# A change to a kernel

A Trainium2 kernel in raw Bass. Each change is traced through the code before it is run; then its result is given, and at the end why.

## The inputs

From the reference program:

~~~python
kernel_name = 'mk_vit_tower_cls_d2_tok_img256_r4_68784e'
~~~

The reference program's inputs, by name, type and shape:

~~~text
x: float32 [128, 1, 96, 96]
cls_tok: float32 [1, 1, 64]
L0_tok_W: float32 [7, 64]
L0_tok_b: float32 [64]
L0_attn_base_phases: float32 [2048, 64]
L0_attn_Wk1: float32 [64, 64]
L0_attn_bk1: float32 [64]
L0_attn_Wk2: float32 [64, 32]
L0_attn_bk2: float32 [32]
L0_attn_Wq1: float32 [64, 64]
L0_attn_bq1: float32 [64]
L0_attn_Wq2: float32 [64, 32]
L0_attn_bq2: float32 [32]
L0_attn_Wvc: float32 [64, 64]
L0_attn_bvc: float32 [64]
L0_attn_Wvp: float32 [64, 64]
L0_attn_bvp: float32 [64]
L0_attn_Wg1: float32 [64, 16]
L0_attn_bg1: float32 [16]
L0_attn_Wg2: float32 [16, 2]
L0_attn_bg2: float32 [2]
L0_attn_ln_g: float32 [64]
L0_attn_ln_b: float32 [64]
L0_attn_Wo: float32 [64, 64]
L0_attn_bo: float32 [64]
L0_ffn_Wg: float32 [8, 64]
L0_ffn_bg: float32 [8]
L0_ffn_W1: float32 [8, 256, 64]
L0_ffn_b1: float32 [8, 256]
L0_ffn_W2: float32 [8, 64, 256]
L0_ffn_b2: float32 [8, 64]
L1_attn_nu_log: float32 [64]
L1_attn_theta_log: float32 [64]
L1_attn_gamma_log: float32 [64]
L1_attn_B_re: float32 [64, 64]
L1_attn_B_im: float32 [64, 64]
L1_attn_C_re: float32 [64, 64]
L1_attn_C_im: float32 [64, 64]
L1_ffn_ln1_w: float32 [64]
L1_ffn_ln2_w: float32 [64]
L1_ffn_wq: float32 [64, 64]
L1_ffn_wk: float32 [32, 64]
L1_ffn_wv: float32 [32, 64]
L1_ffn_wo: float32 [64, 64]
L1_ffn_router_w: float32 [8, 64]
L1_ffn_w1: float32 [8, 170, 64]
L1_ffn_w2: float32 [8, 64, 170]
L1_ffn_w3: float32 [8, 170, 64]
~~~

## The kernel

This version passes the check below. Parts that the changes do not touch are left out, as marked.

~~~python
import numpy as np
import concourse.bass as bass
from concourse import mybir
from contextlib import ExitStack
F32 = mybir.dt.float32
F32R = mybir.dt.float32r
ALU = mybir.AluOpType
ACT = mybir.ActivationFunctionType
AX = mybir.AxisListType
B = 128
D = 64
L = 65
T = 5
NT = L // T
TOK = T * B
HALF = TOK // 2
E = 8
BG = 8
NBG = B // BG
# ... lines 20 to 30 left out
class Room:
    def __init__(self, nc, ctx, phase):
        self.nc, self.ctx, self.phase, self.mine = nc, ctx, phase, []
        ctx.callback(self.hand_back)
    def sb(self, name, shape, dt=F32):
        return self.ctx.enter_context(self.nc.sbuf_tensor(f"{self.phase}_{name}", shape, dt))
    def ps(self, name, rows, cols):
        banks = -(-cols // 512)
        return self.ctx.enter_context(self.nc.psum_tensor(f"{self.phase}_{name}", [rows, banks * 512], F32))
    def sems(self, names):
        new = [self.nc.alloc_semaphore(f"{self.phase}_{n}") for n in names.split()]
        self.mine += new
        return new
# ... lines 44 to 46 left out
class Chain:
    def __init__(self, eng, sem):
        self.eng, self.sem, self.total, self.k, self.i, self.per = eng, sem, 0, 0, 0, 0
# ... lines 50 to 78 left out
def rstd_step(pool, stats, minus_half, rstd_asked, rstd_ready, n):
    pool.wait_ge(rstd_asked, n)
    pool.tensor_tensor(stats[:, 2, :], stats[:, 1, :], minus_half[:, 0:T], ALU.pow).then_inc(rstd_ready, 1)
# ... lines 82 to 89 left out
NH, HD = 4, 16
EARLY = dict(rowsT=32, ident=B, tokW=512, tokb=512, cls=D, wkq1=128, wkq2=128, bkq2=2, wg1=16, wg2=32, bg2=2, bo0=D, wvc=D,
             wvp=128, phase=L, wo0=128, lng=1, lnb=1, stack2=D, quarter=1, half_pi=1,
             feat_sign=1, sin_scale=1, sin_bias=1, causal0=L, pos_norm=L, descend=T * E)
MIDDLE = dict(up0=CH0 * SPLIT, down0=2 * E * D, gate0=E, gbias0=E, b1=CH0, b2=E // 2)
LATE = dict(up1=2 * CH1 * SPLIT, down1=2 * E * D, gate1=E, ln1=1, ln2=1,
# ... lines 96 to 98 left out
    out, at = {}, 0
# ... lines 100 to 103 left out
def tokenizer(nc, x, dram_early, dram_middle, dram_late, early, middle, late, h, minus_half, nT, late_in):
# ... lines 105 to 108 left out
    ec, _ = columns(EARLY)
    with ExitStack() as ctx:
        def sb(name, shape, dt=F32):
            return ctx.enter_context(nc.sbuf_tensor(name, shape, dt))
        def sem(name):
            return ctx.enter_context(nc.semaphore(name))
# ... lines 115 to 129 left out
        with nc.Block() as block:
# ... lines 131 to 137 left out
            def _(pool):
                pool.memset(minus_half[:, :], -0.5).then_inc(half_set, 1)
                pool.wait_ge(half_set, 1)
                pool.memset(nT[D:, :], 1.0).then_inc(ones, 1)
                pool.wait_ge(early_in, 16)
                pool.dma_start(middle[:, :], dram_middle).then_inc(late_in, 16)
                pool.dma_start(late[:, :], dram_late).then_inc(late_in, 16)
# ... lines 145 to 182 left out
            def _(act):
# ... lines 184 to 188 left out
                for half in range(2):
                    act.wait_ge(cols_mm, half + 1)
                    act.copy(Z[:, half * 512:(half + 1) * 512], psZ[:, half * 512:(half + 1) * 512]).then_inc(cols_out, 1)
            @block.vector
            def _(dve):
# ... lines 194 to 198 left out
                dve.tensor_copy(h[:, 0, :], early[:, ec["cls"]]).then_inc(cls_out, 1)
                for i in range(GRID):
                    dve.wait_ge(tok_mm, i + 1)
                    dve.tensor_tensor(h[:, 1 + GRID * i:1 + GRID * (i + 1), :].rearrange("p j d -> p (j d)"),
                                      psH[i % 2][:, :], early[:, ec["tokb"]], ALU.add).then_inc(tok_out, 1)
# ... lines 204 to 211 left out
        sb = Room(nc, ctx, "attention0").sb
# ... lines 213 to 220 left out
def project0(nc, early, c, h, n_all, minus_half, nT, phi, gate_diff):
    NG = 16
    with ExitStack() as ctx:
        room = Room(nc, ctx, "project0")
        sb, ps = room.sb, room.ps
# ... lines 226 to 233 left out
        (step, cen_set, sq_set, rstd_asked, rstd, n_set, T_mm, nT_set, A_mm, tanh1_set, B_mm, tanh2_set,
         phi_set, G_mm, gate_p_set, gate_set, gate_w_set, first_set, table) = room.sems(
# ... lines 236 to 239 left out
        with nc.Block() as block:
            @block.gpsimd
            def _(pool):
                pool.memset(first[:, 0:1], 0.0).then_inc(first_set, 1)
# ... lines 244 to 301 left out
            def _(act):
# ... lines 303 to 306 left out
                def keep_norm(g):
                    act.wait_ge(T_mm, g + 1)
                    act.copy(at(nT, g)[0:D, :], psT[:, 0:TOK]).then_inc(nT_set, 1)
# ... lines 310 to 319 left out
                act.wait_ge(first_set, 1)
# ... lines 321 to 334 left out
            def _(pe):
# ... lines 336 to 354 left out
                def second_layer(g):
# ... lines 356 to 358 left out
                    for half in range(2):
                        for x in range(2):
                            rows = slice(D * x, D * x + D)
# ... lines 362 to 383 left out
def content0(nc, early, c, h, n_all, nT, phi, gate_diff, gates, cs, cs_diag):
    HB = BG // 2
    with ExitStack() as ctx:
        room = Room(nc, ctx, "content0")
        sb, ps = room.sb, room.ps
        kf, qf = ([sb(f"{name}_feat{k}", [128, HB, L]) for k in range(2)] for name in ("key", "query"))
        nTb = sb("nT_batches", [128, BG, L])
        val, score = sb("values", [128, BG, D]), sb("scores", [128, BG, L])
        ang, turns = sb("ang", [128, L]), sb("turns", [128, L])
        cs_norm, th = sb("cs_norm", [128, L]), sb("gate_tanh", [B, L])
        psV, psS, psO = ps("psV", L, BG * D), ps("psS", L, 1024), [ps(f"psO{k}", 128, HB * L) for k in range(2)]
        psV = psV[:, :].rearrange("s (b d) -> s b d", d=D)
        psS = psS[:, :].rearrange("s (k n) -> s k n", k=2)
        (c_blank, c_step, c_feat, c_nTb, c_V, c_val, c_S, c_score, c_O, c_out, c_ang, c_cs, c_tanh, c_tab, moved_set, added) = room.sems(
# ... lines 398 to 400 left out
        with nc.Block() as block:
            @block.gpsimd
            def _(pool):
                pool.memset(val[64:, :, :], 0.0).then_inc(c_blank, 1)
                pool.memset(score[64:, :, :], 0.0).then_inc(c_blank, 1)
                pool.wait_ge(c_blank, 2)
                for g in range(NT):
                    need(pool, added, g)
                    tokens = slice(g * T, (g + 1) * T)
                    pool.tensor_tensor(n_all[:, tokens, :], n_all[:, tokens, :],
                                       early[:, c["bo0"]].unsqueeze(1).to_broadcast([B, T, D]), ALU.add).then_inc(moved_set, 1)
# ... lines 412 to 415 left out
            def _(act):
# ... lines 417 to 422 left out
                def values(i):
                    act.wait_ge(c_V, i + 1)
                    need(act, c_O, i)
                    act.copy(val[0:L, :, :], psV[:, :, :]).then_inc(c_val, 1)
# ... lines 427 to 437 left out
            def _(pe):
                def values(i):
# ... lines 440 to 444 left out
                def scores(i):
                    pe.wait_ge(c_feat, i * 2 + 2)
                    need(pe, c_score, i * 2)
                    for j in range(HB):
                        for half in range(2):
                            rows = slice(D * half, D * half + D)
# ... lines 451 to 472 left out
            def _(dve):
# ... lines 474 to 481 left out
                def turn_back(k):
# ... lines 483 to 486 left out
                    dve.tensor_tensor(cs_diag[:, tokens, :], early[:, c["stack2"]].unsqueeze(1).to_broadcast([128, T, D]),
                                      cs_norm[:, tokens].unsqueeze(2).to_broadcast([128, T, D]), ALU.mult).then_inc(c_tab, 1)
# ... lines 489 to 500 left out
                def keep_outputs(i):
                    dve.wait_ge(c_O, i + 1)
                    dve.tensor_copy(group(0, i).rearrange("p t b -> p b t"),
                                    psO[i % 2][:, 0:HB * L].rearrange("s (b t) -> s b t", t=L)).then_inc(c_out, 1)
# ... lines 505 to 517 left out
def combine0(nc, early, c, h, nT, phi, gates, cs, cs_diag, late_in):
    W = 8
    TILES = [(0, 1)] + [(1 + W * k, W) for k in range((L - 1) // W)]
    N = len(TILES)
    with ExitStack() as ctx:
        room = Room(nc, ctx, "combine0")
        sb, ps = room.sb, room.ps
# ... lines 525 to 534 left out
        (step, half_set, P_mm, z_set, Q_mm, C_mm, con_set, pos_set, mix_set, cen_set, sq_set, rstd_asked, rstd, normed_set,
         N_mm, NT_set, W_mm, added) = room.sems(
            "step half_set P_mm z_set Q_mm C_mm con_set pos_set mix_set cen_set sq_set rstd_asked rstd normed_set "
            "N_mm NT_set W_mm added")
        ident = early[:, c["ident"]]
        def over(x, n):
            return x[:, 0:n].unsqueeze(2).to_broadcast([B, n, D])
        with nc.Block() as block:
# ... lines 543 to 551 left out
            def _(dve):
                chain = Chain(dve, step)
                def sums(g):
                    t0, n = TILES[g]
                    dve.wait_ge(P_mm, g + 1)
                    need(dve, Q_mm, g - 1)
                    before = z[(g - 1) % 2][:, TILES[g - 1][1] - 1, :] if g else None
                    for k in range(n):
                        values, turn = psP[:, k * B:(k + 1) * B], cs[:, t0 + k:t0 + k + 1]
# ... lines 561 to 609 left out
            def _(act):
# ... lines 611 to 624 left out
                def turned(g):
# ... lines 626 to 628 left out
                    rows, pairs = (slice(0, D), 1) if n == 1 else (slice(0, 128), n // 2)
                    act.activation(normedT[g % 2][rows, 0:pairs, :].rearrange("p k b -> p (k b)"), psN[rows, 0:pairs * B],
                                   ACT.Identity, bias=early[rows, c["lnb"]], scale=early[rows, c["lng"]]).then_inc(NT_set, 1)
# ... lines 632 to 648 left out
            def _(pe):
                def position_values(g):
# ... lines 651 to 656 left out
                    last.then_inc(P_mm, 1)
                def contents(g):
                    t0, n = TILES[g]
                    need(pe, con_set, g)
                    for k in range(n):
                        for half in range(2):
                            rows = slice(D * half, D * half + D)
# ... lines 664 to 713 left out
    for at, (values, place, top) in enumerate(((val, first, m1), (left, second, m2))):
        over = lambda x: x.unsqueeze(2).to_broadcast([B, T, E])
        yield from chain.spread(dve.tensor_reduce(top, values, axis=AX.X, op=ALU.max))
# ... lines 717 to 735 left out
def moe(nc, layer, late, early, src, resid, out, minus_half, ahead=None):
    c, ec = columns(LATE if layer else MIDDLE)[0], columns(EARLY)[0]
    up_cols, down_cols, gate_cols = (c[f"{k}{layer}"] for k in ("up", "down", "gate"))
    NUP = up_cols.stop - up_cols.start
    PAIRS = E // 2
# ... lines 741 to 746 left out
    col_of, piece_ends, at = {}, [], 0
# ... lines 748 to 778 left out
    with ExitStack() as ctx:
        room = Room(nc, ctx, f"moe{layer}")
        sb, ps = room.sb, room.ps
# ... lines 782 to 801 left out
        (step, w_hi_set, w_lo_set, rstd_asked, rstd, n_set, hi_set, lo_set, T_mm, nTr_set, L_mm,
         L_read, exp_asked, exp_set, routed, up_mm, gate_mm, hid_act, hid_dve, down_mm, y_out, out_mm, scaled_set,
         summed, added, stored, pool_step, act_taken, last_sum, silu_table) = room.sems(
# ... lines 805 to 807 left out
        if ahead:
            (exps, ang_set, trig_set, tg_set, part_set, lam_set, in_set, carry_mm, out_set, into_mm, into_set, through_mm,
             through_set, zeros) = room.sems("exps ang_set trig_set tg_set part_set lam_set in_set carry_mm out_set into_mm "
                                             "into_set through_mm through_set zeros")
            psO, psI, W = psU[3], psY_both, 2 * D
            lc = columns(LATE)[0]
            powers = early[:, ec["descend"]][:, E - T:E]
        ident = early[:, ec["ident"]]
# ... lines 816 to 847 left out
        with nc.Block() as block:
# ... lines 849 to 896 left out
            def _(act):
                scale = late[:, c["ln2"]] if layer == 1 else 1.0
                def high_weights(p):
                    if p == GATE:
                        act.activation(w_gate[:, 0:E], late[:, gate_cols], ACT.Copy, scale=scale).then_inc(w_hi_set, 1)
                    else:
                        begin, end = piece_begins[p], piece_ends[p]
                        cols = slice(up_cols.start + begin, up_cols.start + end)
                        act.activation(w_hi[:, begin:end], late[:, cols], ACT.Copy, scale=scale).then_inc(w_hi_set, 1)
                def high_parts(g):
                    act.wait_ge(n_set, g + 1)
                    need(act, T_mm, g * len(TURNS))
                    act.copy(split[:, :, 0:D].bitcast(F32R), nrm[:, :, :]).then_inc(hi_set, 1)
                def keep_transposed(g, slot, part):
# ... lines 911 to 913 left out
                    act.copy(nTr[slot][:, t0 * B:t1 * B], psM[:, 0:(t1 - t0) * B]).then_inc(nTr_set, 1)
                def exponentials(g):
                    act.wait_ge(exp_asked, g + 1)
                    if layer == 0:
                        act.activation(tiny["ex"][:, :], tiny["diff"][:, :], ACT.Exp).then_inc(exp_set, 1)
                    else:
                        act.activation(small["prob"][:, :, :], small["d"][:, :, :], ACT.Tanh, scale=0.5).then_inc(exp_set, 1)
# ... lines 921 to 930 left out
                def evict(g, u):
# ... lines 932 to 937 left out
                    elif not on_dve[u]:
# ... lines 939 to 941 left out
                        act.activation(hid[hid_of[u]][:, :], psU[u % 4][:, 0:HALF], ACT.Relu,
                                       bias=late[:, c["b1"]][:, k:k + 1]).then_inc(hid_act, 1)
# ... lines 944 to 964 left out
                def tables_ahead():
                    act.wait_ge(carry_mm, 1)
                    act.activation(ahead.out_w[:, D:], psO[:, 0:T * D], ACT.Copy, scale=ahead.w[:, lc["c_sign"]]).then_inc(out_set, 1)
                    act.wait_ge(into_mm, 1)
                    act.copy(ahead.into[:, 0:2 * W], psI[:, 0:2 * W]).then_inc(into_set, 1)
                    act.copy(ahead.into[D:, 2 * W:], psI[D:, 2 * W:3 * W]).then_inc(into_set, 1)
                    act.wait_ge(through_mm, 1)
                    act.copy(ahead.through[0:D, :], psO[0:D, 0:T * D]).then_inc(through_set, 1)
                    act.copy(ahead.through[D:, D:], psO[D:, 0:(T - 1) * D]).then_inc(through_set, 1)
                    act.copy(ahead.last_through[D:, :], psO[D:, 0:D]).then_inc(through_set, 1)
# ... lines 975 to 1021 left out
            def _(dve):
# ... lines 1023 to 1052 left out
                def ask_routing(g):
                    dve.wait_ge(L_mm, g + 1)
                    dve.tensor_reduce(S["val"], logits_ps, axis=AX.X, op=ALU.add).then_inc(L_read, 1)
# ... lines 1056 to 1058 left out
                        yield from chain.spread(dve.tensor_tensor(S["val"], S["val"],
                                                                  late[:, c["gbias0"]].unsqueeze(1).to_broadcast([B, T, E]), ALU.add))
# ... lines 1061 to 1097 left out
                def end_routing(g):
                    dst = weights[:, bass.ds(g * T, T), :]
                    if layer == 0:
                        dve.wait_ge(exp_set, g + 1)
# ... lines 1102 to 1107 left out
                    else:
# ... lines 1109 to 1118 left out
                        dve.wait_ge(exp_set, g + 1)
                        yield from chain.spread(dve.tensor_scalar(S["val"], S["prob"], -1.0, 1.0, ALU.mult, ALU.add))
                        yield from chain.spread(dve.reciprocal(S["eq"], S["val"]))
                        yield from chain.spread(dve.scalar_tensor_tensor(S["val"], S["prob"], 1.0, S["eq"], ALU.add, ALU.mult))
# ... lines 1123 to 1173 left out
                def low_weights(p):
# ... lines 1175 to 1181 left out
                    if layer == 0:
                        dve.tensor_tensor(dst, late[:, src_cols], high.bitcast(F32), ALU.subtract).then_inc(w_lo_set, 1)
# ... lines 1184 to 1208 left out
            def _(pe):
# ... lines 1210 to 1277 left out
                def entry_weights_ahead():
                    for k, rows, at in ((4, 0, 0), (3, D, 0), (2, 0, W), (1, D, W), (0, D, 2 * W)):
                        last = pe.matmul(psI[rows:rows + D, at:at + W], ahead.in_w[:, :], ahead.lam[:, T - k, :] if k else ident,
                                         start=True, stop=True)
                    last.then_inc(into_mm, 1)
                def through_weights_ahead():
                    pe.wait_ge(out_set, 2)
                    for rows in (0, D):
                        last = pe.matmul(psO[rows:rows + D, 0:T * D], ahead.in_w[:, :], ahead.out_w[:, 0:T * D], start=True, stop=True)
# ... lines 1287 to 1324 left out
class RecurrenceAhead:
    def __init__(self, sb, w):
        W = 2 * D
        self.w = w
        self.ex, self.theta, self.gam = (sb(f"ahead_{n}", [128, 1]) for n in ("ex", "theta", "gam"))
        self.ang, self.turns = sb("ahead_ang", [128, 2 * T]), sb("ahead_turns", [128, 2 * T])
        self.trig, self.mod = sb("ahead_trig", [128, 2, T]), sb("ahead_mod", [128, T])
        self.part, self.lam = [sb(f"ahead_part{k}", [128, W]) for k in range(2)], sb("ahead_lambda", [128, T, W])
        self.in_w, self.out_w = sb("ahead_in_w", [128, D]), sb("ahead_out_w", [128, (T + 1) * D])
        self.into, self.through = sb("ahead_into", [128, 3 * W]), sb("ahead_through", [128, T * D])
        self.last_through = sb("ahead_last_through", [128, D])
        self.n_tile = [sb(f"ahead_n_tile{k}", [B, T, D]) for k in range(2)]
def recurrence(nc, early, h, minus_half, ahead):
    ec, _ = columns(EARLY)
    W, AHEAD = 2 * D, len(ahead.n_tile)
    with ExitStack() as ctx:
        room = Room(nc, ctx, "recur")
        sb, ps = room.sb, room.ps
        lam, out_w, into, through, last_through, n_tile = (
            ahead.lam, ahead.out_w, ahead.into, ahead.through, ahead.last_through, ahead.n_tile)
        nT = [sb(f"nT{k}", [128, 3, B]) for k in range(2)]
# ... lines 1346 to 1349 left out
        (step, cen_set, sq_set, rstd_asked, rstd, n_set, T_mm, nT_set, S_mm, s_set, Y_mm, added) = room.sems(
            "step cen_set sq_set rstd_asked rstd n_set T_mm nT_set S_mm s_set Y_mm added")
        ident = early[:, ec["ident"]]
        with nc.Block() as block:
            @block.gpsimd
            def _(pool):
                for g in range(AHEAD, NT):
                    rstd_step(pool, stats[g % 3], minus_half, rstd_asked, rstd, g + 1 - AHEAD)
            @block.scalar
            def _(act):
# ... lines 1360 to 1363 left out
                def keep_transposed(g):
                    act.wait_ge(T_mm, g + 1)
                    need(act, Y_mm, g - 1)
                    need(act, S_mm, g - 1)
                    act.copy(nT[g % 2][:, :, :].rearrange("p k b -> p (k b)"), psT[g % 2][:, 0:3 * B]).then_inc(nT_set, 1)
                def keep_state(g):
                    act.wait_ge(S_mm, g + 1)
                    need(act, Y_mm, g)
                    act.copy(s[g % 2][:, :], psS[g % 2][:, 0:B]).then_inc(s_set, 1)
# ... lines 1373 to 1381 left out
            def _(pe):
                def transposes(g):
                    need(pe, n_set, g + 1 - AHEAD)
                    need(pe, nT_set, g - 1)
                    for k, t in enumerate((0, 2, 3)):
                        last = pe.transpose(psT[g % 2][:, k * B:(k + 1) * B],
                                            n_tile[g % 2][:, t:t + 2, :].rearrange("b t d -> b (t d)"), ident)
                    last.then_inc(T_mm, 1)
                def state(g):
                    need(pe, s_set, g - 1)
                    for k in range(3):
                        last = pe.matmul(psS[g % 2][:, 0:B], into[:, k * W:(k + 1) * W], nT[g % 2][:, k, :],
# ... lines 1394 to 1397 left out
                    last.then_inc(S_mm, 1)
                def outputs(g):
                    need(pe, added, g - 1)
                    y = psY[g % 2]
                    pe.matmul(y[:, 0:T * D], nT[g % 2][:, 0, :], through[:, :], start=True, stop=False)
                    pe.matmul(y[:, 2 * D:T * D], nT[g % 2][:, 1, :], through[:, 0:3 * D], start=False, stop=False)
                    last = pe.matmul(y[:, 4 * D:T * D], nT[g % 2][:, 2, :], last_through[:, :], start=False, stop=(g == 0))
# ... lines 1405 to 1418 left out
            def _(dve):
# ... lines 1420 to 1435 left out
                                      ALU.mult).then_inc(n_set, 1)
                def residual(g):
                    dve.wait_ge(Y_mm, g + 1)
                    tile = h[:, g * T:(g + 1) * T, :].rearrange("b t d -> b (t d)")
                    dve.tensor_tensor(tile, tile, psY[g % 2][:, 0:T * D], ALU.add).then_inc(added, 1)
                centre(AHEAD)
                variance(AHEAD)
                for g in range(NT):
                    if g < NT - 3:
                        centre(g + 3)
                    if g < NT - 2:
                        normalise(g + 2)
                    if g >= 1:
                        residual(g - 1)
# ... lines 1450 to 1464 stand in the diff
        sb, ps = room.sb, room.ps
        cen, stats = [sb(f"cen{k}", [B, T, D]) for k in range(3)], [sb(f"stats{k}", [B, 5, T]) for k in range(3)]
        sq, halves = sb("sq", [B, T, D]), sb("halves", [B, 2 * T])
# ... lines 1468 to 1476 stand in the diff
        with nc.Block() as block:
            @block.gpsimd
            def _(pool):
                pool.memset(halves[:, :], -0.5).then_inc(half_set, 1)
                pool.wait_ge(half_set, 1)
                for g in range(NT):
                    pool.memset(nT[D:, g * TOK:(g + 1) * TOK], 0.0).then_inc(blank, 1)
                    pool.wait_ge(blank, g + 1)
                    pool.wait_ge(factors_asked, 2 * g + 2)
                    two = stats[g % 3][:, 3:5, :].rearrange("b x t -> b (x t)")
# ... lines 1487 to 1492 stand in the diff
                def centre(g):
                    mean = stats[g % 3][:, 0, :]
                    tile = h[:, g * T:(g + 1) * T, :]
                    chain.link(dve.tensor_reduce(mean, tile, axis=AX.X, op=ALU.add))
                    chain.link(dve.tensor_scalar(mean, mean, 1.0 / D, None, ALU.mult))
                    dve.tensor_tensor(cen[g % 3][:, :, :], tile, over_width(mean), ALU.subtract).then_inc(cen_set, 1)
                def variance(g):
                    total, var, both = stats[g % 3][:, 0, :], stats[g % 3][:, 1, :], stats[g % 3][:, 2, :]
                    dve.wait_ge(sq_set, g + 1)
                    chain.link(dve.tensor_reduce(total, sq[:, :, :], axis=AX.X, op=ALU.add))
                    dve.tensor_scalar(var, total, 1.0 / D, EPS_LN, ALU.mult, ALU.add).then_inc(factors_asked, 1)
                    dve.tensor_scalar(both, total, (1.0 + EPS_RMS) / D, EPS_LN * EPS_RMS, ALU.mult, ALU.add).then_inc(factors_asked, 1)
                def normalise(g):
# ... lines 1506 to 1511 left out
                def rotate(src, table, g, dst):
                    angles = late[:, c[table]][:, g * T:(g + 1) * T].unsqueeze(2).to_broadcast([128, T, B])
                    return dve.tensor_tensor(dst.rearrange("p (t b) -> p t b", b=B),
                                             src[:, 0:TOK].rearrange("p (t b) -> p t b", b=B), angles, ALU.mult)
                def keys(g):
                    dve.wait_ge(K_mm, g + 1)
                    need(dve, F_mm, g - 1)
                    rotate(psK, "ropek", g, k_parts[g % 2][:, :]).then_inc(k_parts_set, 1)
                def queries(g):
                    dve.wait_ge(Q_mm, g + 1)
                    rotate(psQ, "ropeq", g, at(qx, g)).then_inc(q_set, 1)
# ... lines 1523 to 1540 left out
            def _(act):
# ... lines 1542 to 1545 left out
                def transposed(g):
                    act.wait_ge(T_mm, g + 1)
                    act.activation(at(nT, g)[0:D, :], psT[0:D, 0:TOK], ACT.Copy, scale=late[0:D, c["ln1"]]).then_inc(nT_set, 1)
                def folded(g):
                    act.wait_ge(F_mm, g + 1)
                    act.copy(at(kx, g), psF[:, 0:TOK]).then_inc(k_set, 1)
                def keep_sides(g):
                    act.wait_ge(V_mm, g + 1)
                    if g < NT - 1:
                        act.wait_ge(T_mm, g + 2)
                    act.copy(sides[:, :, g * T:(g + 1) * T].rearrange("p q t -> p t q"),
                             side_ps.rearrange("p (t q) -> p t q", t=T)).then_inc(side_set, 1)
# ... lines 1558 to 1570 left out
            def _(pe):
                def transposes(g):
                    pe.wait_ge(n_set, g + 1)
                    need(pe, nT_set, g)
                    for t in range(T):
                        last = pe.transpose(psT[0:D, t * B:(t + 1) * B], n_tile[g % 2][:, t, :], early[:, ec["ident"]])
                    last.then_inc(T_mm, 1)
                def product(g, psum, w, read, done):
                    pe.wait_ge(nT_set, g + 1)
                    pe.wait_ge(blank, g + 1)
                    need(pe, read, g)
                    for begin, n in pieces():
                        last = pe.matmul(psum[:, begin:begin + n], late[:, c[w]], nT[:, g * TOK + begin:g * TOK + begin + n],
                                         start=True, stop=True)
                    last.then_inc(done, 1)
                def fold(g):
                    pe.wait_ge(k_parts_set, g + 1)
                    need(pe, k_set, g)
                    for begin, n in pieces():
                        last = pe.matmul(psF[:, begin:begin + n], late[:, c["fold"]], k_parts[g % 2][:, begin:begin + n],
                                         start=True, stop=True)
                    last.then_inc(F_mm, 1)
                def values_side(g):
                    pe.wait_ge(nT_set, g + 1)
                    need(pe, side_set, g)
                    tokens = at(nT, g).rearrange("p (t q j) -> p t q j", t=T, j=4)
                    for j in range(4):
                        last = pe.matmul(side_ps[32 * j:32 * j + 32, :], late[:, c["wv"]], tokens[:, :, :, j], start=True, stop=True)
                    last.then_inc(V_mm, 1)
                transposes(0)
                for g in range(NT):
                    product(g, psK, "wkx", k_parts_set, K_mm)
                    values_side(g)
                    if g < NT - 1:
                        transposes(g + 1)
                    if g > 0:
# ... lines 1607 to 1635 stand in the diff
        def over_keys(per_row):
            return per_row.unsqueeze(2).to_broadcast([128, per_row.shape[1], L])
        with nc.Block() as block:
            @block.gpsimd
            def _(pool):
                def keys(i):
                    need(pool, S_mm, (i - 1) * PER)
                    for hd in range(NH):
                        rows = slice(32 * hd, 32 * hd + 32)
# ... lines 1645 to 1661 stand in the diff
                            pe.matmul(psS[q % 2][64 * j:64 * j + 64, pair, :], unit[:, :],
                                      mask[:, :, :].rearrange("t h s -> t (h s)"), start=True, stop=False)
                        for j in range(2):
                            b = QUAD * q + 2 * pair + j
                            last = pe.matmul(psS[q % 2][64 * j:64 * j + 64, pair, :], by_token(qx)[:, 1:, b],
                                             kb[i % 2][:, b % BG, :, :].rearrange("p h s -> p (h s)"), start=False, stop=True)
                    last.then_inc(S_mm, 1)
                def turn(q):
                    pe.wait_ge(prob_set, q + 1)
                    need(pe, pT_set, q * 2)
                    for pair in range(2):
                        for hd in range(NH):
                            last = pe.transpose(psP[:, pair, hd * 128:(hd + 1) * 128], prob[q % 3][:, pair * NH + hd, :],
                                                early[:, ec["ident"]])
                        last.then_inc(P_mm, 1)
                def values(q):
                    i = q // PER
                    pe.wait_ge(val_set, i + 1)
                    need(pe, y_set, q)
                    for pair in range(2):
                        pe.wait_ge(pT_set, q * 2 + (pair + 1))
                        for j in range(2):
                            b = 2 * pair + j
                            at = b * TQ
                            for hd in range(NH):
                                last = pe.matmul(psO[32 * hd:32 * hd + 32, at:at + TQ],
                                                 val[i % 2][:, QUAD * (q % PER) + b, hd // 2, :],
                                                 probT[q % 2][:, pair, hd, j * TQ:(j + 1) * TQ], start=True, stop=True)
                    last.then_inc(O_mm, 1)
                def values_turned(i):
                    need(pe, val_set, i)
# ... lines 1693 to 1699 stand in the diff
                    if 2 <= q < NQ + 2:
                        turn(q - 2)
                    if q < NQ and q % PER == 0:
# ... lines 1703 to 1717 stand in the diff
                    need(dve, P_mm, (q - 2) * 2)
                    dve.tensor_reduce(top[q % 2][:, :].rearrange("t (b h) -> t b h", b=2), view, axis=AX.X,
                                      op=ALU.max).then_inc(top_set, 1)
                    dve.wait_ge(top_set, q + 1)
                    dve.tensor_tensor(prob[q % 3][:, :, :].rearrange("t (b h) s -> t b h s", b=2), view,
                                      top[q % 2][:, :].rearrange("t (b h) -> t b h", b=2).unsqueeze(3).to_broadcast([128, 2, NH, L]),
                                      ALU.subtract).then_inc(sub_set, 1)
                def normalise(q):
                    dve.wait_ge(exp_set, q + 1)
                    dve.tensor_reduce(total[q % 2][:, :], prob[q % 3][:, :, :], axis=AX.X, op=ALU.add).then_inc(total_set, 1)
                    dve.wait_ge(total_set, q + 1)
                    dve.reciprocal(inv[q % 2][:, :], total[q % 2][:, :]).then_inc(inv_set, 1)
                    dve.wait_ge(inv_set, q + 1)
                    dve.tensor_tensor(prob[q % 3][:, :, :], prob[q % 3][:, :, :], over_keys(inv[q % 2][:, :]),
                                      ALU.mult).then_inc(prob_set, 1)
                for q in range(NQ + 1):
                    if q < NQ:
# ... lines 1735 to 1738 left out
            def _(act):
                def keep_values(i):
                    act.wait_ge(V_mm, i + 1)
                    need(act, O_mm, (i - 1) * PER)
                    act.copy(val[i % 2][0:L, :, :, 0:HD].rearrange("s b g d -> s (b g) d"),
                             psV.rearrange("s (n d) -> s n d", d=HD)).then_inc(val_set, 1)
                def exponential(q):
                    act.wait_ge(sub_set, q + 1)
                    act.activation(prob[q % 3][:, :, :], prob[q % 3][:, :, :], ACT.Exp).then_inc(exp_set, 1)
                def keep_turned(q):
                    need(act, O_mm, q - 1)
                    for pair in range(2):
                        act.wait_ge(P_mm, q * 2 + (pair + 1))
                        act.copy(probT[q % 2][0:L, pair, :, :].rearrange("s h t -> s (h t)"), psP[:, pair, :]).then_inc(pT_set, 1)
                def keep_outputs(q):
# ... lines 1754 to 1760 stand in the diff
                    if 2 <= q < NQ + 2:
                        keep_turned(q - 2)
                    if q < NQ:
# ... lines 1764 to 1771 stand in the diff
    NPAIR = len(PAIRS)
    with ExitStack() as ctx:
        room = Room(nc, ctx, "output1")
        sides = [room.sb(f"sides{k}", [128, TOK]) for k in range(2)]
        psA, psB = ([room.ps(f"{name}{k}", 128, TOK) for k in range(2)] for name in ("psA", "psB"))
        A_mm, sides_set, B_mm, x_set, h_set = room.sems("A_mm sides_set B_mm x_set h_set")
        ident = early[:, ec["ident"]]
        with nc.Block() as block:
            @block.tensor
            def _(pe):
                def project(k):
                    g, n = PAIRS[k]
                    need(pe, sides_set, k - 1)
                    for begin, cols in pieces():
                        for s in range(n):
                            at = (g + s) * TOK + begin
                            last = pe.matmul(psA[k % 2][D * s:D * s + D, begin:begin + cols], late[:, c["wo1"]],
                                             yT[:, at:at + cols], start=True, stop=True)
                    last.then_inc(A_mm, 1)
                def turn(k):
                    rows = D * PAIRS[k][1]
                    pe.wait_ge(sides_set, k + 1)
                    need(pe, x_set, k - 1)
                    for t in range(T):
                        last = pe.transpose(psB[k % 2][:, t * 128:t * 128 + rows], sides[k % 2][0:rows, t * B:(t + 1) * B],
                                            ident[0:rows, 0:rows])
# ... lines 1798 to 1804 left out
            def _(act):
                for k in range(NPAIR):
                    rows = D * PAIRS[k][1]
                    act.wait_ge(A_mm, k + 1)
                    need(act, B_mm, k - 1)
                    act.copy(sides[k % 2][0:rows, :], psA[k % 2][0:rows, 0:TOK]).then_inc(sides_set, 1)
# ... lines 1811 to 1818 left out
            def _(pool):
                for k, (g, n) in enumerate(PAIRS):
                    tile = slice(g * T, (g + n) * T)
                    pool.wait_ge(x_set, k + 1)
                    pool.tensor_tensor(h[:, tile, :], h[:, tile, :], x[:, tile, :], ALU.add).then_inc(h_set, 1)
def program(nc, x, early_d, middle_d, late_d, out, phases=99):
    with ExitStack() as ctx:
        def sb(name, shape, dt=F32):
            return ctx.enter_context(nc.sbuf_tensor(name, shape, dt))
        early = sb("early", [128, columns(EARLY)[1]])
        late = sb("late", [128, columns(LATE)[1]])
        h = sb("h", [B, L, D])
        n_all = sb("n_all", [B, L, D])
        minus_half = sb("minus_half", [B, T])
        late_in = ctx.enter_context(nc.semaphore("late_in"))
        with ExitStack() as both:
            ahead = RecurrenceAhead(lambda name, shape: both.enter_context(nc.sbuf_tensor(name, shape, F32)), late)
            with nc.sbuf_tensor("middle", [128, columns(MIDDLE)[1]], F32) as middle:
                with nc.sbuf_tensor("attention0_nT", [128, L * B], F32) as nT:
                    tokenizer(nc, x, early_d, middle_d, late_d, early, middle, late, h, minus_half, nT, late_in)
                    if phases > 1:
                        attention0(nc, early, h, n_all, minus_half, nT, late_in)
                if phases > 2:
                    moe(nc, 0, middle, early, h, h, None, minus_half, ahead)
            if phases > 3:
                recurrence(nc, early, h, minus_half, ahead)
        if phases > 4:
            attention1(nc, late, early, h, n_all, minus_half)
        if phases > 5:
            moe(nc, 1, late, early, n_all, h, out, minus_half)
def resize_matrix(n):
    scale = n / GRID
    at = (np.arange(GRID) + 0.5) * scale - 0.5
# ... lines 1852 to 1860 left out
def shape_constants():
# ... lines 1862 to 1864 left out
    rows = np.concatenate([m2 @ lo2 @ lo1, m2 @ hi2 @ lo1, m1 @ lo1, m1 @ hi1])
# ... lines 1866 to 1874 left out
    rope = np.tile(np.concatenate([np.cos(emb), np.sin(emb) * swap_sign]), (NH, 1))
    J = np.zeros((128, 128))
    J[row[64:], row[:64]], J[row[:64], row[64:]] = -1, 1
    return {
        "rowsT": rows.T, "ident": np.eye(128), "stack2": np.concatenate([np.eye(64)] * 2),
# ... lines 1880 to 1888 left out
        "mask1": np.where(s <= q, 0.0, -1e30).T[1:],
# ... lines 1890 to 1893 left out
    for name, at in cols.items():
# ... lines 1895 to 1943 left out
        for hd in range(NH):
# ... lines 1945 to 1949 left out
    for hd in range(NH):
# ... lines 1951 to 1977 left out
~~~

## The check

Each version is built for the chip and then run in the instruction-level simulator with its race detector on. The run must end, and the outputs must be finite and agree with the reference within bounds. A version can fail by a data race, a semaphore race, a deadlock, NaN or inf, wrong values, a read of memory that it has not written, or a refusal by the build. The simulator fills memory that was never written with NaN and refuses most reads of bytes that still belong to an earlier tile.

## Change 1, to the kernel above

~~~diff
--- before.py
+++ after.py
@@ -1450,15 +1450,21 @@
                     if g < NT - 3:
                         variance(g + 3)
                 residual(NT - 1)
+class HeadsMade:
+    def __init__(self, sb):
+        self.kb = [sb(f"keys_b{k}", [128, BG, NH, L]) for k in range(2)]
+        self.val = [sb(f"values{k}", [128, BG, 2, 32]) for k in range(2)]
+        self.mask, self.unit = sb("mask", [128, NH, L], mybir.dt.bfloat16), sb("unit", [128, L - 1], mybir.dt.bfloat16)
 def attention1(nc, late, early, h, x, minus_half):
     with ExitStack() as ctx:
         sb = Room(nc, ctx, "attention1").sb
         nT, qx, kx = sb("nT", [128, L * B]), sb("queries", [128, L * B]), sb("keys", [128, L * B])
         sides = sb("values_side", [128, B // 4, L])
-        project1(nc, late, early, h, x, minus_half, nT, qx, kx, sides)
-        heads1(nc, late, early, nT, qx, kx, sides)
+        made = HeadsMade(sb)
+        project1(nc, late, early, h, x, minus_half, nT, qx, kx, sides, made)
+        heads1(nc, late, early, nT, qx, kx, sides, made)
         output1(nc, late, early, h, x, nT)
-def project1(nc, late, early, h, x, minus_half, nT, qx, kx, sides):
+def project1(nc, late, early, h, x, minus_half, nT, qx, kx, sides, made):
     c, ec = columns(LATE)[0], columns(EARLY)[0]
     with ExitStack() as ctx:
         room = Room(nc, ctx, "project1")
@@ -1468,9 +1474,9 @@
         n_tile, k_parts = [sb(f"n_tile{k}", [B, T, D]) for k in range(2)], [sb(f"k_parts{k}", [128, TOK]) for k in range(2)]
         psT, psQ, psK, psF = ps("psT", 128, TOK), ps("psQ", 128, TOK), ps("psK", 128, TOK), ps("psF", 128, TOK)
         (step, half_set, cen_set, sq_set, factors_asked, factors, x_set, n_set, T_mm, nT_set, Q_mm, q_set, K_mm, k_parts_set,
-         F_mm, k_set, V_mm, side_set, blank) = room.sems(
+         F_mm, k_set, V_mm, side_set, blank, made_set) = room.sems(
             "step half_set cen_set sq_set factors_asked factors x_set n_set T_mm nT_set Q_mm q_set K_mm k_parts_set "
-            "F_mm k_set V_mm side_set blank")
+            "F_mm k_set V_mm side_set blank made_set")
         side_ps = psT[:, TOK:TOK + T * B // 4]
         def at(t, g):
             return t[:, g * TOK:(g + 1) * TOK]
@@ -1487,6 +1493,16 @@
                     pool.tensor_tensor(two, stats[g % 3][:, 1:3, :].rearrange("b x t -> b (x t)"), halves[:, :],
                                        ALU.pow).then_inc(factors, 1)
                     pool.wait_ge(factors, g + 1)
+                    if g in (4, 6):
+                        pool.memset(made.kb[g // 2 - 2][:, :, :, :], 0.0).then_inc(made_set, 1)
+                        pool.wait_ge(made_set, g - 3)
+                    if g in (5, 7):
+                        pool.memset(made.val[(g - 5) // 2][:, :, :, :], 0.0).then_inc(made_set, 1)
+                        pool.wait_ge(made_set, g - 3)
+                pool.tensor_copy(made.mask[:, :, :], late[:, c["mask1"]].unsqueeze(1).to_broadcast([128, NH, L])).then_inc(made_set, 1)
+                pool.wait_ge(made_set, 5)
+                pool.tensor_copy(made.unit[:, :], early[:, ec["ident"]][:, 0:L - 1]).then_inc(made_set, 1)
+                pool.wait_ge(made_set, 6)
             @block.vector
             def _(dve):
                 chain = Chain(dve, step)
@@ -1607,29 +1623,27 @@
                         fold(g - 1)
                     product(g, psQ, "wqx", q_set, Q_mm)
                 fold(NT - 1)
-def heads1(nc, late, early, nT, qx, kx, sides):
+def heads1(nc, late, early, nT, qx, kx, sides, made):
     c, ec = columns(LATE)[0], columns(EARLY)[0]
-    BF16 = mybir.dt.bfloat16
     HL = NH * L
     TQ = L - 1
     QUAD = 4
     NQ = B // QUAD
     PER = BG // QUAD
+    FIRST = slice(QUAD * TQ, QUAD * TQ + B)
     with ExitStack() as ctx:
         room = Room(nc, ctx, "heads1")
         sb, ps = room.sb, room.ps
-        kb = [sb(f"keys_b{k}", [128, BG, NH, L]) for k in range(2)]
-        val = [sb(f"values{k}", [128, BG, 2, 32]) for k in range(2)]
+        kb, val, mask, unit = made.kb, made.val, made.mask, made.unit
         prob = [sb(f"prob{k}", [128, 2 * NH, L]) for k in range(3)]
         probT = [sb(f"probT{k}", [128, 2, NH, 128]) for k in range(2)]
         top, total, inv = ([sb(f"{name}{k}", [128, 2 * NH]) for k in range(2)] for name in ("top", "total", "inv"))
-        mask, unit = sb("mask", [128, NH, L], BF16), sb("unit", [128, TQ], BF16)
         psS = [ps(f"psS{k}", 128, 1024)[:, :].rearrange("t (b n) -> t b n", b=2)[:, :, 0:HL] for k in range(2)]
         psP = ps("psP", L, 1024)[:, :].rearrange("s (b n) -> s b n", b=2)
         psO, psV = ps("psO", 128, 512), ps("psV", L, 512)[:, 0:BG * 32]
-        (consts, zeroed, kb_set, V_mm, val_set, S_mm, top_set, sub_set, exp_set, total_set, inv_set, prob_set, P_mm, pT_set,
+        (blank, first_keys, kb_set, V_mm, val_set, S_mm, top_set, sub_set, exp_set, total_set, inv_set, prob_set, P_mm, pT_set,
          O_mm, y_set, first_mm, first_set) = room.sems(
-            "consts zeroed kb_set V_mm val_set S_mm top_set sub_set exp_set total_set inv_set prob_set P_mm pT_set "
+            "blank first_keys kb_set V_mm val_set S_mm top_set sub_set exp_set total_set inv_set prob_set P_mm pT_set "
             "O_mm y_set first_mm first_set")
         def by_token(t):
             return t[:, :].rearrange("p (t b) -> p t b", b=B)
@@ -1645,17 +1659,17 @@
                         ins = pool.tensor_copy(kb[i % 2][rows, :, hd, :].rearrange("p b t -> p t b"),
                                                by_token(kx)[rows, :, i * BG:(i + 1) * BG])
                     ins.then_inc(kb_set, 1)
-                    pool.wait_ge(kb_set, i + 1)
-                for i in range(NBG):
-                    if i < 2:
-                        pool.memset(kb[i][:, :, :, :], 0.0).then_inc(zeroed, 1)
-                        pool.wait_ge(zeroed, i + 1)
+                    pool.wait_ge(kb_set, i)
+                for i in range(1, NBG):
                     keys(i)
             @block.tensor
             def _(pe):
                 def scores(q):
                     i = q // PER
-                    pe.wait_ge(kb_set, i + 1)
+                    if i == 0:
+                        pe.wait_ge(first_keys, NH)
+                    else:
+                        pe.wait_ge(kb_set, i)
                     need(pe, sub_set, q - 1)
                     for pair in range(2):
                         for j in range(2):
@@ -1693,7 +1707,7 @@
                     for k in range(PER):
                         last = pe.transpose(psV[:, k * 128:(k + 1) * 128], sides[:, i * PER + k, :], early[:, ec["ident"]])
                     last.then_inc(V_mm, 1)
-                pe.wait_ge(consts, 6)
+                pe.matmul(psO[:, FIRST], late[:, c["wvh"]], nT[:, 0:B], start=True, stop=True).then_inc(first_mm, 1)
                 for q in range(NQ + 3):
                     if q < NQ:
                         scores(q)
@@ -1703,15 +1717,14 @@
                         values_turned(q // PER)
                     if q >= 3:
                         values(q - 3)
-                pe.wait_ge(y_set, NQ)
-                pe.matmul(psO[:, 0:B], late[:, c["wvh"]], nT[:, 0:B], start=True, stop=True).then_inc(first_mm, 1)
             @block.vector
             def _(dve):
-                dve.tensor_copy(mask[:, :, :], late[:, c["mask1"]].unsqueeze(1).to_broadcast([128, NH, L])).then_inc(consts, 1)
-                dve.tensor_copy(unit[:, :], early[:, ec["ident"]][:, 0:TQ]).then_inc(consts, 1)
+                for hd in (0, 1):
+                    rows = slice(32 * hd, 32 * hd + 32)
+                    dve.tensor_copy(kb[0][rows, :, hd, :].rearrange("p b t -> p t b"),
+                                    by_token(kx)[rows, :, 0:BG]).then_inc(first_keys, 1)
                 for k in range(2):
-                    dve.memset(val[k][:, :, :, :], 0.0).then_inc(consts, 1)
-                    dve.memset(probT[k][64:, :, :, :], 0.0).then_inc(consts, 1)
+                    dve.memset(probT[k][64:, :, :, :], 0.0).then_inc(blank, 1)
                 def less_maximum(q):
                     dve.wait_ge(S_mm, q + 1)
                     view = psS[q % 2].rearrange("t b (h s) -> t b h s", s=L)
@@ -1754,7 +1767,12 @@
                     act.wait_ge(O_mm, q + 1)
                     into = nT[:, :].rearrange("p (t b) -> p b t", b=B)[:, q * QUAD:(q + 1) * QUAD, 1:]
                     act.copy(into, psO[:, 0:QUAD * TQ].rearrange("p (b t) -> p b t", t=TQ)).then_inc(y_set, 1)
-                act.wait_ge(consts, 6)
+                for hd in (2, 3):
+                    rows = slice(32 * hd, 32 * hd + 32)
+                    act.copy(kb[0][rows, :, hd, :].rearrange("p b t -> p t b"), by_token(kx)[rows, :, 0:BG]).then_inc(first_keys, 1)
+                act.wait_ge(first_mm, 1)
+                act.copy(nT[:, 0:B], psO[:, FIRST]).then_inc(first_set, 1)
+                act.wait_ge(blank, 2)
                 for q in range(NQ + 4):
                     if q >= 4:
                         keep_outputs(q - 4)
@@ -1764,8 +1782,7 @@
                         exponential(q)
                         if q % PER == 0:
                             keep_values(q // PER)
-                act.wait_ge(first_mm, 1)
-                act.copy(nT[:, 0:B], psO[:, 0:B]).then_inc(first_set, 1)
+                act.wait_ge(first_set, 1)
 def output1(nc, late, early, h, x, yT):
     c, ec = columns(LATE)[0], columns(EARLY)[0]
     PAIRS = [(2 * k, 2 if 2 * k + 1 < NT else 1) for k in range((NT + 1) // 2)]
~~~

### Trace

1. Hunks in order.
 - `HeadsMade` allocates `kb` x2, `val` x2, `mask` and `unit` in the attention1 room. `project1` and `heads1` take `made`.
 - project1 gains the semaphore `made_set`.
 - Pool in project1 gains four memsets and two copies (`mask`, `unit`).
 - heads1 drops its own allocations, swaps `consts, zeroed` for `blank, first_keys`, and adds `FIRST`.
 - Pool keys run from i=1 with `wait_ge(kb_set, i)`. `scores` waits on `first_keys` or `kb_set`.
 - PE's first-token matmul moves to the front, into `psO[:, FIRST]`. The `consts` and `y_set, NQ` waits go.
 - DVE copies heads 0 and 1 of group 0 and keeps only the `probT` memsets.
 - ACT copies heads 2 and 3, evicts `FIRST` early, waits `blank` 2, and ends on `first_set` 1.

2. Space: can project1 hold the moved tiles? Per partition, `kb` is 2 x 8·4·65·4 = 16640, `val` 2 x 2048 = 4096, `mask` 520 and `unit` 128, which makes 21384 bytes. project1's own tiles are `cen` 3840, `stats` 300, `sq` 1280, `halves` 40, `n_tile` 2560 and `k_parts` 5120, which makes 13140. The new project1 peak above the shared tiles is 34524. heads1 held 21384 + `prob` 6240 + `probT` 8192 + 192 = 36008 before and still does, over the same shared base. The old peak fitted and is 1484 bytes higher, so project1 fits. output1 adds only 5120 to the moved tiles.

3. Pool in project1. At g=4, kb[0] is zeroed and the wait is for 1. At g=5, val[0], wait 2. At g=6, kb[1], wait 3. At g=7, val[1], wait 4. The indices `g // 2 - 2` give 0 and 1, and `(g - 5) // 2` gives 0 and 1. Then `mask` waits 5 and `unit` waits 6. Only Pool increments and waits on `made_set`, so no wait can be met by another increment. All operands are SBUF; Pool never touches PSUM. `c` and `ec` are defined in project1, and `late` and `early` are already read by project1's PE. The source slices match those the DVE used, with `TQ` = `L - 1` = 64.

4. Can the inserted Pool work stall project1? PE waits `blank, g + 1` and others wait `factors`. The added instructions wait only on their own completions, so later `blank` increments are late but arrive. No cycle forms.

5. Writers before readers in heads1. `kb` zeros, `val` zeros, `mask` and `unit` come from Pool in the previous Block, each awaited by Pool before that Block ends. Does a Block's end order them for PE, ACT and DVE? The version before change 1 already relies on it: the last `side_set` increment (13) has no waiter in project1, where `need(pe, side_set, g)` reaches 12, yet heads1 reads `sides`. The new tiles use that same boundary with an extra completed wait.

6. Group 0 keys. DVE writes `kb[0]` rows 0:32 and 32:64 for hd 0 and 1. ACT writes rows 64:96 and 96:128 for hd 2 and 3. The views are `[32, L, BG]` on both sides, as in Pool's `keys(i)` with i=0. Each instruction's single input and its output start on the same partition. Total increments are 2 + 2 = 4. PE waits `first_keys, NH` = 4, the full final total, so no subset from one engine can satisfy it. The zero blocks outside each head's diagonal stay from project1.

7. Later groups. Pool at i=1 writes `kb[1]`; `need(pool, S_mm, 0)` asks for nothing that matters, since no earlier reader exists, and `kb_set` becomes 1. PE at q=2 (i=1) waits `kb_set` 1. At i=2 Pool waits `S_mm` 2, after scores 0 and 1 have read `kb[0]`. Those scores waited for all four `first_keys`, so the Pool overwrite is also ordered after the DVE and ACT writes. A middle i=8 waits `S_mm` 14, and scores(13) is the last reader of group 6 in `kb[0]`. The last i=15 leaves `kb_set` 15, which PE waits for at q=30 and 31. Pool's own `wait_ge(kb_set, i)` matches the count after i trips.

8. Was anything lost with `consts`? `probT` rows 64: are zeroed by DVE and ACT writes rows 0:65, so row 64 overlaps. ACT executes `wait_ge(blank, 2)` before the loop holding `keep_turned`, so zero comes first. PE reads `probT` only after `pT_set`, which ACT raises after that wait. `val` row 64 and its padding columns were zeroed a Block earlier, before `keep_values`. Every wait that `consts` carried has a replacement.

9. Early matmul. `FIRST` is 4·64 = 256 to 384, inside the 512 columns of `psO`, and the operand shapes match the old form. It reads `nT[:, 0:B]`, finished in project1. ACT waits `first_mm` 1 before overwriting `nT[:, 0:B]`, which closes the write-after-read. Does anything in heads1 need the old token 0 of `nT`? Queries come from `qx`, keys from `kx` and values from `sides`, while `keep_outputs` writes only `[..., 1:]`, that is columns 128 onward. No later reader exists before output1.

10. Bank conflict: can PE's `values(0)` write `psO` while ACT still reads `FIRST` in the same bank? PE has no wait on `first_set`. However, `values(0)` waits `pT_set` 1 before its first write, and ACT raises it in `keep_turned(0)`, issued after the `FIRST` copy. The Trainium skill's PSUM page states that ScalarE's queue is strict FIFO and that an engine-attached increment fires on completion, so a later ACT copy's increment follows the earlier copy. Pool's `keys` uses the same shape, with one `ins.then_inc` covering four copies, so the checker's model has to honour it there too. Between the first matmul and `values(0)` PE writes only `psS`, `psP` and `psV`, which are other banks (4 + 2 + 1, with `psO` the eighth).

11. Accumulation bits: `values` uses `start=True, stop=True` for every product, so clearing bits in `psO` cannot disturb `FIRST`, already complete and evicted.

12. Start-up cycle? PE's first matmul waits on nothing. ACT does two copies, waits `first_mm` 1, then `blank` 2. DVE does two copies and two memsets with no waits. PE's `scores(0)` then gets `first_keys` 4. No cycle.

13. Block end. PE no longer waits `y_set, NQ`, so `y_set` 32 has no waiter; `values(31)` waits 31. Does this expose the final `nT` write or the hand-back of the semaphore? Lines 44 to 46 are left out. The old code ended ACT with the `first_set` increment on a write to `nT` that nobody awaited, and output1 read that data. The last `y_set` now stands in the same position, so the same Block end covers it. ACT's `wait_ge(first_set, 1)` is already met. The removed PE wait had protected `psO[:, 0:B]` against the late matmul, which no longer exists.

14. Names: semaphores carry the phase prefix, so `project1_blank` and `heads1_blank` differ, and the tensor `attention1_keys` differs from `attention1_keys_b0`. No printed line still uses `consts`, `zeroed` or `BF16`; lines 1735 to 1738 are not printed. Both unpackings match their strings in length, 20 names and 18 names.

15. Weighing: no fault is found. The riskiest new access is ACT's read of `psO[:, FIRST]` beside later PE writes to that bank, closed by `pe.wait_ge(pT_set, q * 2 + (pair + 1))` with ACT's in-order completion. Next is the shared filling of `kb[0]`, closed by `pe.wait_ge(first_keys, NH)`. The forecast is a pass.

Verdict before the run: it passes the check (chance of passing: 91 in 100).

### Result

The version passed the check. It also gave the right result on a Trainium2 chip.

## Why change 1 passed

A near version failed with a data race:

~~~text
RaceCondition: Serialization hazard (Pool instruction with Q7 core 4 writing SBUF partitions 64-79 then Pool instruction with Q7 core 0 writing SBUF partitions 64-79): the earlier instruction is Pool instruction #300 and engine Pool is only synchronized with Pool instructions through #299 when the current instruction issues; two Q7 cores both reading, or both writing, the same 16 SBUF partitions at the same time can corrupt data and hang the Pool engine (seen on trn2 hardware). Make the Pool engine wait for the earlier instruction's completion before it issues the current one.
Earlier instruction:
[cut]
~~~

From that version to this one:

~~~diff
--- before.py
+++ after.py
@@ -1496,7 +1496,10 @@
                     if g in (4, 6):
                         pool.memset(made.kb[g // 2 - 2][:, :, :, :], 0.0).then_inc(made_set, 1)
+                        pool.wait_ge(made_set, g - 3)
                     if g in (5, 7):
                         pool.memset(made.val[(g - 5) // 2][:, :, :, :], 0.0).then_inc(made_set, 1)
+                        pool.wait_ge(made_set, g - 3)
                 pool.tensor_copy(made.mask[:, :, :], late[:, c["mask1"]].unsqueeze(1).to_broadcast([128, NH, L])).then_inc(made_set, 1)
+                pool.wait_ge(made_set, 5)
                 pool.tensor_copy(made.unit[:, :], early[:, ec["ident"]][:, 0:L - 1]).then_inc(made_set, 1)
                 pool.wait_ge(made_set, 6)
~~~

The easiest place to break was the Pool stream in project1. A memset of `made.kb` or `made.val` starts at partition 0, so by the settled counting from the start partition Q7 core 4 writes partitions 64-79. The next Pool compute instruction is `pool.memset(nT[D:, g * TOK:(g + 1) * TOK], 0.0)` of the following trip. It starts at partition 64, so core 0 writes 64-79.

The deciding rule comes from the message: two Q7 cores must not both write the same 16 partitions at once. Different buffers do not help. The GPSIMD page adds that consecutive Pool instructions are no barrier between the cores.

The near version had no wait after these four memsets, and the checker reported exactly core 4, then core 0, on 64-79. The pair is likely the `made.kb` memset at g=4 and the `nT` memset at g=5, since the message's instruction text is cut. Here `pool.wait_ge(made_set, g - 3)` asks for 1, 2, 3 and 4 after the memsets at g = 4, 5, 6 and 7, so each finishes before the next `nT` memset issues. The added wait for 5 lies between two copies that both start at partition 0, where the core split is the same; whether it is needed was not run.

The trace in hindsight. The forecast was right, but the central risk was not closed as a risk. Step 3 quoted the waits for 1 to 4 that decide the case, yet used them only to show that no foreign increment meets them. Neither it nor step 4 set the start at partition 0 beside the start of `nT[D:, ...]` at 64. Step 15 ranked the `psO` read as the riskiest access, while the near version's run shows a Pool hazard.

Step 5 rests in part on left-out ACT lines of project1 and on what a Block's end orders. The pass supports that reliance and step 13's, and the space forecast of step 2.

To carry over. When a Pool instruction is inserted among others that start at a different partition, map each Q7 core from the operand's start partition, and check that Pool waits for completion between two instructions whose different cores write the same 16 partitions, even in separate buffers.
